# Moving the per-tile degree and surplus sums of the neighbour-maximum phase from the Vector engine to accumulating activations on the Scalar engine

A Trainium2 kernel in raw Bass, reviewed for correctness before it was run.

## The reference

~~~python
import numpy as np
import jax
import jax.numpy as jnp
def _softmax(x, axis=-1):
    return jax.nn.softmax(x, axis=axis)
def _gelu(x):
    return jax.nn.gelu(x, approximate=True)
def _silu(x):
    return jax.nn.silu(x)
def _sigmoid(x):
    return jax.nn.sigmoid(x)
def _layernorm(x, axis=-1, eps=1e-5):
    m = jnp.mean(x, axis=axis, keepdims=True)
    v = jnp.var(x, axis=axis, keepdims=True)
    return (x - m) / jnp.sqrt(v + eps)
def _scatter_add(tgt, idx, src, axis=0):
    return tgt.at[idx].add(src)
def _segment_sum(src, seg, n):
    return jax.ops.segment_sum(src, seg, n)
kernel_name = 'mk_adj_resnorm_d4_adj_128_d11013'
def setup_inputs(seed: int = 0):
    np.random.seed(seed)
    _w = jnp.asarray
    def _rec_inputs():
        import jax
        import jax.numpy as jnp
        _gk = jax.random.key(seed)
        x = -0.000929 + 1 * jax.random.normal(jax.random.fold_in(_gk, 1), (8192, 128), jnp.float32)
        _a = jax.random.bernoulli(jax.random.fold_in(_gk, 2), 0.00195312, (8192, 8192))
        _a = jnp.logical_or(_a, jnp.swapaxes(_a, -1, -2))
        _a = jnp.logical_or(_a, jnp.eye(8192, dtype=bool))
        adj = _a.astype(jnp.int32)
        return x, adj
    x, adj = _rec_inputs()
    def _L0_gnn_setup():
        import jax
        import jax.numpy as jnp
        import numpy as np
        from jax import lax
        N = 8192
        F = 128
        CHUNK = 64
        key = jax.random.key(seed)
        kx, ka = jax.random.split(key)
        X = jax.random.normal(kx, (N, F), dtype=jnp.float32)
        adj = jax.random.randint(ka, (N, N), 0, 2, dtype=jnp.int32)
        return {'X': X, 'adj': adj}
    _L0_gnn_all = _L0_gnn_setup()
    _L0_gnn_in = {k: v for k, v in _L0_gnn_all.items() if k in ()}
    del _L0_gnn_all
    def _L1_gnn_setup():
        import jax, jax.numpy as jnp
        import numpy as np
        N = 8192
        IN = 128
        OUT = 128
        THR = 0.0001
        ALPHA = 0.2
        NEG = -1000000000.0
        key = jax.random.key(seed)
        k1, k2, k3, k4 = jax.random.split(key, 4)
        inp = jax.random.normal(k1, (N, IN), jnp.float32)
        W = jax.random.normal(k2, (IN, OUT), jnp.float32) * (1.414 * np.sqrt(2.0 / (IN + OUT)))
        a = jax.random.normal(k3, (2 * OUT, 1), jnp.float32) * (1.414 * np.sqrt(2.0 / (2 * OUT + 1)))
        adj = jax.random.randint(k4, (N, N), 0, 2, jnp.int32)
        return {'input': inp, 'W': W, 'a': a, 'adj': adj, 'M': N}
    _L1_gnn_all = _L1_gnn_setup()
    _L1_gnn_in = {k: v for k, v in _L1_gnn_all.items() if k in ('W', 'a', )}
    del _L1_gnn_all
    def _L2_gnn_setup():
        import jax, jax.numpy as jnp
        import numpy as np
        N = 8192
        IN_F = 128
        OUT_F = 128
        ALPHA = 0.2
        NEG_FILL = -9000000000000000.0
        key = jax.random.key(seed)
        k_adj, k_h, k_w, k_a = jax.random.split(key, 4)
        adj = jax.random.randint(k_adj, (N, N), 0, 2, dtype=jnp.int32)
        h = jax.random.normal(k_h, (N, IN_F), dtype=jnp.float32)
        W = jax.random.normal(k_w, (IN_F, OUT_F), dtype=jnp.float32) * (2.0 / (IN_F + OUT_F)) ** 0.5
        a = jax.random.normal(k_a, (2 * OUT_F, 1), dtype=jnp.float32) * (2.0 / (2 * OUT_F + 1)) ** 0.5
        return {'adj': adj, 'h': h, 'W': W, 'a': a}
    _L2_gnn_all = _L2_gnn_setup()
    _L2_gnn_in = {k: v for k, v in _L2_gnn_all.items() if k in ('W', 'a', )}
    del _L2_gnn_all
    def _L3_gnn_setup():
        import jax, jax.numpy as jnp
        import numpy as np
        NEG_INF = -1000000000.0
        key = jax.random.key(seed)
        k1, k2, k3, k4 = jax.random.split(key, 4)
        N, Fin, Fout = (8192, 128, 128)
        h = jax.random.normal(k1, (N, Fin), dtype=jnp.float32)
        adj = jax.random.randint(k2, (N, N), 0, 2, dtype=jnp.int32)
        W = jax.random.normal(k3, (Fin, Fout), dtype=jnp.float32) * (1.0 / np.sqrt(Fin))
        a = jax.random.normal(k4, (2 * Fout,), dtype=jnp.float32) * (1.0 / np.sqrt(2 * Fout))
        return {'h': h, 'adj': adj, 'W': W, 'a': a}
    _L3_gnn_all = _L3_gnn_setup()
    _L3_gnn_in = {k: v for k, v in _L3_gnn_all.items() if k in ('W', 'a', )}
    del _L3_gnn_all
    return {
        "x": x,
        "adj": adj,
        "L1_gnn_W": _L1_gnn_in["W"],
        "L1_gnn_a": _L1_gnn_in["a"],
        "L2_gnn_W": _L2_gnn_in["W"],
        "L2_gnn_a": _L2_gnn_in["a"],
        "L3_gnn_W": _L3_gnn_in["W"],
        "L3_gnn_a": _L3_gnn_in["a"],
    }
def reference(x, adj, L1_gnn_W, L1_gnn_a, L2_gnn_W, L2_gnn_a, L3_gnn_W, L3_gnn_a):
    import jax
    import jax.numpy as jnp
    def _L0_gnn_ref(X, adj):
        import jax
        import jax.numpy as jnp
        import numpy as np
        from jax import lax
        N = 8192
        F = 128
        CHUNK = 64
        neg = jnp.finfo(X.dtype).min
        mask = adj != 0
        n, f = X.shape
        def body(_, mrows):
            vals = jnp.max(jnp.where(mrows[:, :, None], X[None, :, :], neg), axis=1)
            has_nbr = jnp.any(mrows, axis=1)
            return (None, jnp.where(has_nbr[:, None], vals, jnp.zeros((), X.dtype)))
        _, out = lax.scan(body, None, mask.reshape(n // CHUNK, CHUNK, n))
        return out.reshape(n, f)
    def _L1_gnn_ref(input, W, a, adj, M):
        import jax, jax.numpy as jnp
        import numpy as np
        N = 8192
        IN = 128
        OUT = 128
        THR = 0.0001
        ALPHA = 0.2
        NEG = -1000000000.0
        h = input @ W
        a_src = a[:OUT, 0]
        a_dst = a[OUT:, 0]
        e = jax.nn.leaky_relu((h[:M] @ a_src)[:, None] + (h @ a_dst)[None, :], negative_slope=ALPHA)
        valid = (adj[:M] > 0) & (h.sum(axis=1) != 0)[None, :]
        att = jax.nn.softmax(jnp.where(valid, e, NEG), axis=1)
        att = jnp.where(valid, att, 0.0)
        L = valid.sum(axis=1).astype(h.dtype)
        top = att.max(axis=1)
        attention = jnp.where(att >= THR, att, 0.0) * L[:, None]
        attention = jnp.where((top > THR)[:, None], attention, 0.0)
        h_prime = attention @ h
        return jax.nn.elu(h[:M] + h_prime)
    def _L2_gnn_ref(adj, h, W, a):
        import jax, jax.numpy as jnp
        import numpy as np
        N = 8192
        IN_F = 128
        OUT_F = 128
        ALPHA = 0.2
        NEG_FILL = -9000000000000000.0
        Wh = h @ W
        Wh1 = Wh @ a[:OUT_F, :]
        Wh2 = Wh @ a[OUT_F:, :]
        e = jax.nn.leaky_relu(Wh1 + Wh2.T, ALPHA)
        attention = jnp.where(adj > 0, e, jnp.float32(NEG_FILL))
        attention = jax.nn.softmax(attention, axis=1)
        h_prime = attention @ Wh
        return jax.nn.elu(h_prime)
    def _L3_gnn_ref(h, adj, W, a):
        import jax, jax.numpy as jnp
        import numpy as np
        NEG_INF = -1000000000.0
        Fout = W.shape[1]
        Wh = h @ W
        a1, a2 = (a[:Fout], a[Fout:])
        s_key = Wh @ a1
        s_qry = Wh @ a2
        e = jax.nn.leaky_relu(s_qry[:, None] + s_key[None, :], negative_slope=0.2)
        scores = jnp.where(adj > 0, e, jnp.float32(NEG_INF))
        attention = jax.nn.softmax(scores, axis=1)
        h_prime = attention @ Wh
        return jax.nn.elu(h_prime)
    x = _layernorm(x + _L0_gnn_ref(x, adj), axis=-1)
    x = _layernorm(x + _L1_gnn_ref(x, L1_gnn_W, L1_gnn_a, adj, 8192), axis=-1)
    x = _layernorm(x + _L2_gnn_ref(adj, x, L2_gnn_W, L2_gnn_a), axis=-1)
    x = _layernorm(x + _L3_gnn_ref(x, adj, L3_gnn_W, L3_gnn_a), axis=-1)
    return x
_drawn_inputs = setup_inputs
def setup_inputs(seed=0):
    import zlib
    import numpy as np
    out = dict(_drawn_inputs(seed))
    spreads = {}
    factors = {}
    for name, (base, spread) in spreads.items():
        noise = np.random.default_rng([zlib.crc32(name.encode()), seed]).standard_normal(out[name].shape)
        drawn = base * np.exp(spread * noise) if base else spread * noise
        out[name] = jnp.asarray(drawn.astype(out[name].dtype))
    for name, factor in factors.items():
        out[name] = (out[name] * factor).astype(out[name].dtype)
    return out
~~~

## The kernel before

This version passed the check below.

Parts that the change does not touch are left out, as marked.

~~~python
from contextlib import ExitStack
import concourse.bass as bass
from concourse import mybir
F32 = mybir.dt.float32
BF16 = mybir.dt.bfloat16
FP8 = mybir.dt.float8e4
I32 = mybir.dt.int32
U32 = mybir.dt.uint32
U8 = mybir.dt.uint8
U16 = mybir.dt.uint16
ALU = mybir.AluOpType
ACT = mybir.ActivationFunctionType
AXX = mybir.AxisListType.X
P = 128
N = 8192
F = 128
T = N // P
WORD = 16
WPG = P // WORD
COLS = 2 * WPG
NW = N // WORD
EXPONENT = 0x7F800000
TOP_BIT = 2.0 ** WORD
MORE = 8
DEEP = 4
SLOTS = 24
SIZES = (12, 3, 2, 2, 5)
GROUPS = len(SIZES)
FIRST = [sum(SIZES[:g]) for g in range(GROUPS)]
SURE = 2
HALF = SLOTS // 2
LATER = 2
SRT = (SLOTS + 7) // 8 * 8
CI = 512
NC = N // CI
TC = CI // P
STORE_AT = (0, 1, 3, 5)
STORES = TC * len(STORE_AT)
TRB = 8
PIECES = 4
PW = N // PIECES
HT = PW // P // TRB
COUNT_AT = {2: (0, 1), 3: (2,), 4: (3,), 5: (4,), 6: (5,), 7: (6, 7)}
BIG = 3.0e38
LOWEST_AT = 8
XQ = 4
SPLIT_BEHIND = {1: (0,), 2: (1, 2), 3: (3,)}
EPS = 1e-5
THR = 1e-4
TINY = 1e-30
QJ = T // 4
SPREAD_AT = 51
THETA_AT = 56
RATIO_AT = 8
CHAIN = 2
LN_EXP = "natural_log_exp_and_others"
STEPS_SET = "sigmoid_and_others"
WR = 8
BATCH = 8
AR = BATCH + 2
AHEAD_AT = 1
LAG = BATCH + 2
STEEP = 2.0 ** 30
EXPO_AT = 50
XW_AT = 36
NORM = 8
BEHIND = 4
WARM = 4
WARM_UP = 20
GXP = 8
WEIGHED_FIRST = 3
OWN_FIRST = tuple(range(1, T, 2))
OWN_AT = {12: 8, 24: 24, 34: 40, 46: 56}
OWN = tuple(OWN_AT.values())
# ... lines 75 to 78 left out
SPARE = []
SEMS = []
# ... lines 81 to 90 left out
class Phase:
# ... lines 92 to 96 left out
    def take(self, name):
        self.all.append(self.nc.alloc_semaphore(name=name))
# ... lines 99 to 148 left out
def neighbour_max(nc, x, adj, mask_t, x_ext, nm, deg, consts, constants):
    ident_b, ident, powers, code_no, firsts, row_no, sel, found, due, stats = consts
    nohas = found
    with ExitStack() as ctx:
        sb = lambda n, s, d: ctx.enter_context(nc.sbuf_tensor(n, s, d))
        sem = SEMS[0]
        adjb = sb("adjb", [P, PIECES, PW], I32)
        stage = sb("stage", [P, 2, T, CI], FP8)
        lone = sb("lone", [P, 2, 2, CI], FP8)
        top = sb("top", [P, 2, CI], F32)
        merged = sb("merged", [P, CI], F32)
        ring = sb("ring", [P, SLOTS, F], F32)
        xs = sb("xs", [P, 3, T, F], BF16)
        codes = sb("codes", [P, NW], F32)
        opens = sb("opens", [P, T, WPG], F32)
        top_bit = sb("top_bit", [P, 1], F32)
        keys = sb("keys", [P, NW + (DEEP - 1) * MORE], F32)
        many = sb("many", [P, MORE], F32)
        many_no = sb("many_no", [P, MORE], I32)
        many_high = sb("many_high", [P, DEEP - 1, MORE], F32)
        srt = sb("srt", [P, SRT], F32)
        bit = stats[:, 0:SRT, 1].bitcast(I32)
        base = sb("base", [P, SRT], I32)
        pad = sb("pad", [P, SRT], F32)
        junk = stats[:, :, 0]
        idx = sb("idx", [P, 2, SRT], U32)
        need = sb("need", [P, 2, 4], BF16)
        need_i = sb("need_i", [1, 2, 4], I32)
        missed = sb("missed", [P, 1], F32)
        missed_all = sb("missed_all", [P, 1], F32)
        flag = sb("flag", [P, 1], I32)
        ones = sb("ones", [P, 1], BF16)
        tp = [ctx.enter_context(nc.psum_tensor(f"tp{i}", [P, TRB, P], BF16)) for i in range(2)]
        tally = ctx.enter_context(nc.psum_tensor("tally", [P, T, COLS], F32))
        first_ps = ctx.enter_context(nc.psum_tensor("first_ps", [P, 2, CI], F32))
        sums = ctx.enter_context(nc.psum_tensor("sums", [P, 2, CI], F32))
        cnt, code_ps, before = tally[:, :, COLS - 1], tally[:, :, 0:WPG], tally[:, :, WPG:COLS - 1]
        spare_sums = tally[:, :, :].rearrange("p t c -> p (t c)")[:, 0:2 * CI].rearrange("p (a n) -> p a n", a=2)
        sums_of = lambda n, lasts: spare_sums if lasts and n > TC * 2 and n % 2 else sums[:, :, :]
        turned_ps = tp[1][:, :, :].rearrange("p a b -> p (a b)").bitcast(F32)
        need_ps = tp[1][0:1, 0, 0:8].bitcast(F32)
        high = keys[:, 0:NW]
        low_half = adjb[:, :, :].bitcast(BF16).rearrange("p h (n two) -> p h n two", two=2)[:, :, :, 0]
        constants_on_pool, constants_on_vector, again = constants(merged)
        x_in = [sem(f"x_in{k}") for k in range(XQ)]
        sel_made = sem("sel_made")
        x_copied = sem("x_copied")
        x_back = sem("x_back")
        rows_step = sem("rows_step")
        x_added = sem("x_added")
        split = sem("split")
        low_ready = sem("low_ready")
        low_in = sem("low_in")
        adj_in = [sem(f"adj_in{h}") for h in range(PIECES)]
        transposed = sem("transposed")
        evacuated = sem("evacuated")
        stage_out = [sem("stage_out0"), sem("stage_out1")]
        counted = sem("counted")
        opens_made = sem("opens_made")
        opens_free = sem("opens_free")
        cnt_used = sem("cnt_used")
        first_made = sem("first_made")
        lone_made = sem("lone_made")
        need_made = sem("need_made")
        need_summed = sem("need_summed")
        need_in = sem("need_in")
        sums_ready = sem("sums_ready")
        sums_used = sem("sums_used")
        top_turned = sem("top_turned")
        top_merged = sem("top_merged")
        top_used = sem("top_used")
        dve_step = sem("dve_step")
        side_step = sem("side_step")
        ring_step = sem("ring_step")
        idx_ready = sem("idx_ready")
        upper_free = sem("upper_free")
        lower_free = sem("lower_free")
        rest_free = sem("rest_free")
        gathered = sem("gathered")
# ... lines 228 to 239 left out
        FJ = 32
# ... lines 241 to 247 left out
        def _(sp):
            for h in range(PIECES):
                sp.dma_start(adjb[:, h, :], adj[0:P, h * PW:(h + 1) * PW]).then_inc(adj_in[h], 16)
            def rows(t):
                for h in range(PIECES):
                    hold(sp, transposed, (t - 1) * 8 + (h + 1) * HT)
                    sp.dma_start(adjb[:, h, :], adj[bass.ds(t * P, P), h * PW:(h + 1) * PW]).then_inc(adj_in[h], 16)
            for t in range(1, TC):
                for k in SPLIT_BEHIND[t]:
# ... lines 257 to 265 left out
            with sp.If(more != 0):
                with sp.Fori(0, T) as t:
                    hold(sp, fb_adj_used, t + 1)
                    sp.dma_start(fb_rows, adj[bass.ds(t * P, P), :]).then_inc(fb_adj, 16)
                    with sp.Fori(0, N // FJ) as s:
                        hold(sp, fb_step, (t * (N // FJ) + s) * 3 + 1)
# ... lines 272 to 275 left out
        def _(pool):
# ... lines 277 to 295 left out
            def gather(k, first, number, done):
                for s in range(first, first + number):
                    pool.indirect_dma_start(ring[:, s, :], None, x_ext,
                                            bass.IndirectOffsetOnAxis(ap=idx[:, k, s:s + 1], axis=0)).then_inc(done, 16)
            def report():
                extra.wait(0)
# ... lines 302 to 336 left out
            for quad in range(NC - 1):
                at = slice(quad * TC, (quad + 1) * TC)
                pool.wait_ge(rows_step, quad + 1)
                nc.gpsimd.tensor_tensor(out=nm[:, at, :], in0=nm[:, at, :], in1=x_again[:, at, :], op=ALU.add).then_inc(x_added, 1)
            pool.wait_ge(missed_ready, 1)
            nc.gpsimd.partition_all_reduce(missed_all[:, :], missed[:, :], P, bass.bass_isa.ReduceOp.max).then_inc(missed_shared, 1)
        @block.scalar
        def _(act):
            act.sem_inc(evacuated, 2)
            act.wait_ge(opens_free, 1)
            def lone_pair(p, b):
                hold(act, first_made, p + 1)
                nc.scalar.activation(lone[:, b, :, :], first_ps[:, :, :], ACT.Relu, saturate=False).then_inc(lone_made, 1)
            def phase(t, q, k, turn=True, needs=True, pairs=None, quad=None):
                if 1 <= t <= T:
                    act.wait_ge(counted, t)
                    nc.scalar.activation(opens[:, :, 1:WPG], before, ACT.Relu, bias=top_bit[:, 0:1], scale=-TOP_BIT).then_inc(opens_made, 1)
                for e in range(8):
                    if turn:
                        if k == 0 and e == 0:
                            if quad > 0:
                                act.wait_ge(stage_out[q], quad * STORES * 16)
                        hold(act, transposed, t * 8 + e + 1)
                        nc.scalar.activation(stage[:, q, e * TRB:(e + 1) * TRB, k * P:(k + 1) * P],
                                             tp[e % 2][:, :, :].bitcast(U16), ACT.Sign, saturate=False).then_inc(evacuated, 1)
                    if e == 0 and needs:
                        hold(act, need_summed, t - 1)
                        nc.scalar.activation(need_i[0:1, k % 2, :], need_ps, ACT.Copy).then_inc(need_in, 1)
                    if pairs is not None and e + 1 in pairs[1]:
                        lone_pair(pairs[0] + e + 1, (e + 1) % 2)
                    if e in STORE_AT and t >= TC:
                        store(t // TC - 1, k * len(STORE_AT) + STORE_AT.index(e))
            def store(quad, piece):
                if piece == 0:
                    act.wait_ge(evacuated, 2 + (quad + 1) * TC * 8)
                g = T // STORES
                rows = mask_t[quad, :, piece * g * CI:(piece + 1) * g * CI]
                act.dma_start(rows, stage[:, quad % 2, piece * g:(piece + 1) * g, :].rearrange("p a b -> p (a b)").bitcast(U8)).then_inc(stage_out[quad % 2], 16)
            for k in range(TC):
                phase(k, 0, k, needs=k >= 2, pairs=(-8, {8}) if k == TC - 1 else None, quad=0)
            for k in range(TC):
                phase(TC + k, 1, k, pairs=(8 * k, set(range(1, 9))), quad=0)
            for it in range(1, NC // 2):
                for q in range(2):
                    for k in range(TC):
                        phase((it * 2 + q) * TC + k, q, k, pairs=((it * 2 + q - 1) * 32 + 8 * k, set(range(1, 9))), quad=it)
            for k in range(TC):
# ... lines 384 to 386 left out
            act.wait_ge(missed_shared, 1)
            nc.scalar.activation(flag[:, :], missed_all[:, :], ACT.Copy).then_inc(flag_ready, 1)
        @block.tensor
        def _(pe):
# ... lines 391 to 472 left out
            for it in range(1, NC // 2):
                for q in range(2):
                    for k in range(TC):
                        phase((it * 2 + q) * TC + k, q, k, quad=it * 2 + q - 1)
            for k in range(TC):
                phase(T + k, 0, k, turns=False, needs=k < 2, quad=NC - 1)
            turn_top(NC - 1)
        @block.vector
        def _(dve):
            constants_on_vector(dve)
            dve.sem_inc(sums_used, 1)
            dve.sem_inc(cnt_used, 1)
            steps = Steps(dve, dve_step)
            side = Steps(dve, side_step)
            tree = Steps(dve, ring_step)
            nc.vector.memset(top[:, 0, 0:F], -BIG).then_inc(low_ready, 1)
            steps.do(nc.vector.memset(ones[:, :], 1.0))
            steps.do(nc.vector.memset(opens[:, :, :], TOP_BIT))
            nc.vector.memset(top_bit[:, :], TOP_BIT).then_inc(opens_free, 1)
            steps.do(nc.vector.memset(need[:, :, :], 0.0))
            def split_quarter(i):
                at = slice(i * T // XQ, (i + 1) * T // XQ)
                dve.wait_ge(x_in[i], 16)
                for k in range(3):
                    nc.vector.tensor_copy(xs[:, k, at, :], nm[:, at, :]).then_inc(split, 1)
                    dve.wait_ge(split, 5 * i + 2 * k + 1)
                    if k < 2:
                        nc.vector.tensor_tensor(out=nm[:, at, :], in0=nm[:, at, :], in1=xs[:, k, at, :], op=ALU.subtract).then_inc(split, 1)
                        dve.wait_ge(split, 5 * i + 2 * k + 2)
            def pair(p, n, lasts):
                sums = sums_of(n, lasts)
                if lasts and n > TC * 2:
                    hold(dve, sums_used, p + 1)
                hold(dve, sums_ready, p + 1)
                if n == 0:
                    nc.vector.tensor_copy(top[:, :, :], sums).then_inc(sums_used, 1)
                else:
                    nc.vector.tensor_tensor(out=top[:, :, :], in0=top[:, :, :], in1=sums, op=ALU.max).then_inc(sums_used, 1)
            def larger(to, first, second, number):
                tree.settle()
                return nc.vector.tensor_tensor(out=ring[:, to:to + number, :], in0=ring[:, first:first + number, :],
                                               in1=ring[:, second:second + number, :], op=ALU.max)
            def into(s, first, second):
                tree.settle()
                one = lambda i: nm[:, bass.ds(s, 1), :] if i is None else ring[:, i:i + 1, :]
                return nc.vector.tensor_tensor(out=nm[:, bass.ds(s, 1), :], in0=one(first), in1=one(second), op=ALU.max)
            def merge(quad):
                hold(dve, sums_used, (quad + 1) * (T // 2) + 1)
                nc.vector.tensor_tensor(out=merged[:, :], in0=top[:, 0, :], in1=top[:, 1, :], op=ALU.max).then_inc(top_merged, 1)
            def take_top(quad):
                hold(dve, top_turned, quad + 1)
                tiles = nm[:, bass.ds(quad * TC, TC), :].rearrange("p k f -> p (k f)")
                nc.vector.tensor_tensor(out=tiles, in0=tiles, in1=turned_ps, op=ALU.max).then_inc(top_used, 1)
            rows_done = Steps(dve, rows_step)
            def lowest_of(quad):
# ... lines 528 to 545 left out
            def phase(t, k, extracts=True, finishes=True, quad=None, tops=True):
# ... lines 547 to 550 left out
                def bits(ap):
                    return ap.bitcast(I32)
                def step(e):
                    if quad is not None:
                        pair(quad * 32 + 8 * k + e, 8 * k + e, quad == NC - 1)
                    if quad == NC - 1:
                        between(8 * k + e)
                x, y = codes[:, :], many[:, :]
                by_group = lambda ap: ap.rearrange("p (g w) -> p g w", w=WPG)
                if tops:
                    merge(quad - 1)
                if finishes:
                    hold(dve, gathered, (old + 1) * 16 * SIZES[0])
                    larger(0, 0, h // 2, h // 2).then_inc(upper_free, 1)
                if extracts:
                    hold(dve, counted, s + 1)
                    hold(dve, opens_made, s + 1)
                    steps.did(nc.vector.tensor_tensor(out=bits(by_group(high)), in0=bits(code_ps), in1=bits(opens[:, :, :]), op=ALU.bitwise_and))
                    side.did(nc.vector.tensor_scalar(junk, cnt, -1.0, 0.0, ALU.add, ALU.max))
                    side.did(nc.vector.tensor_reduce(deg[:, bass.ds(s, 1)], cnt, axis=AXX, op=ALU.add))
                if tops:
                    hold(dve, top_merged, quad)
                step(0)
                if tops:
                    take_top(quad - 1)
                if finishes:
                    hold(dve, upper_free, old + 2)
                    tree.did(larger(0, 0, h // 4, h // 4))
                if finishes:
                    tree.did(larger(0, 0, 1, 1))
                if extracts:
                    side.settle()
                    side.did(nc.vector.tensor_reduce(due[:, bass.ds(s, 1)], junk, axis=AXX, op=ALU.add))
                step(1)
                if extracts:
                    steps.settle()
                    side.settle()
                    nc.vector.tensor_tensor(out=by_group(x), in0=code_ps, in1=by_group(high), op=ALU.subtract).then_inc(cnt_used, 1)
                if finishes:
                    into(old, 0, 2).then_inc(lower_free, 1)
                if extracts:
                    hold(dve, cnt_used, s + 2)
                    steps.do(nc.vector.tensor_scalar(bits(high), bits(x), EXPONENT, None, ALU.bitwise_and))
                    steps.did(nc.vector.tensor_tensor(out=x, in0=x, in1=high, op=ALU.subtract))
                step(2)
                if extracts:
                    steps.settle()
                    steps.did(nc.vector.tensor_tensor(out=bits(x), in0=bits(x), in1=code_no[:, :], op=ALU.bitwise_or))
                    side.did(nc.vector.tensor_tensor(out=bits(high), in0=bits(high), in1=code_no[:, :], op=ALU.bitwise_or))
                    steps.settle()
                    steps.did(nc.vector.max(out=y, in_=x))
                step(3)
                if extracts:
                    steps.settle()
                    steps.did(nc.vector.tensor_scalar(many_no[:, :], bits(y), NW - 1, None, ALU.bitwise_and))
# ... lines 606 to 644 left out
                if extracts:
                    steps.settle()
                    steps.did(nc.vector.tensor_scalar(bit, bits(srt[:, :]), 23, None, ALU.logical_shift_right))
                    steps.did(nc.vector.tensor_scalar(base[:, :], bits(srt[:, :]), NW - 1, 4, ALU.bitwise_and, ALU.logical_shift_left))
                    side.did(nc.vector.tensor_scalar(pad[:, :], srt[:, :], 1.0, TOP_BIT, ALU.is_ge, ALU.mult))
                    steps.settle()
                    steps.did(nc.vector.tensor_tensor(out=base[:, :], in0=base[:, :], in1=bit, op=ALU.add))
                    nc.vector.tensor_scalar(need[:, (k + 1) % 2, 0:GROUPS - SURE], srt[:, FIRST[SURE]:FIRST[-1] + 1:SIZES[SURE]], 1.0, None, ALU.is_ge).then_inc(need_made, 1)
                    side.settle()
                    side.did(nc.vector.tensor_reduce(found[:, bass.ds(s, 1)], pad[:, 0:SLOTS], axis=AXX, op=ALU.add))
                    steps.settle()
                    nc.vector.scalar_tensor_tensor(out=idx[:, (k + 1) % 2, :], in0=pad[:, :], scalar=row_no[:, 0:1], in1=base[:, :], op0=ALU.max, op1=ALU.min).then_inc(idx_ready, 1)
            for t in range(1, TC):
                phase(t, t, finishes=t >= 3)
                for i in SPLIT_BEHIND[t]:
                    split_quarter(i)
            dve.wait_ge(low_in, 16)
            for k in range(TC):
                phase(TC + k, k, quad=0, tops=False)
            for quad in range(2, NC):
                for k in range(TC):
                    phase(quad * TC + k, k, quad=quad - 1)
            for k in range(TC):
                phase(T + k, k, extracts=k < 1, finishes=k < 3, quad=NC - 1)
            merge(NC - 1)
            take_top(NC - 1)
            dve.wait_ge(top_used, NC)
            steps.settle()
            side.settle()
            steps.did(nc.vector.scalar_tensor_tensor(out=due[:, :], in0=due[:, :], scalar=TOP_BIT, in1=found[:, :], op0=ALU.mult, op1=ALU.not_equal))
            lowest_of(NC - 1)
            rows_done.settle()
            dve.wait_ge(x_back, 16)
            last = slice(T - TC, T)
            rows_done.did(nc.vector.tensor_tensor(out=nm[:, last, :], in0=nm[:, last, :], in1=x_again[:, last, :], op=ALU.add))
            steps.do(nc.vector.scalar_tensor_tensor(out=lowest, in0=lowest, scalar=0.0, in1=deg[:, :], op0=ALU.is_le, op1=ALU.mult))
            steps.do(nc.vector.tensor_scalar(lowest, lowest, 1.0, None, ALU.min))
            steps.do(nc.vector.tensor_tensor(out=due[:, :], in0=due[:, :], in1=lowest, op=ALU.max))
            nc.vector.tensor_reduce(missed[:, :], due[:, :], axis=AXX, op=ALU.max).then_inc(missed_ready, 1)
            steps.do(nc.vector.tensor_scalar(nohas[:, :], deg[:, :], 0.0, None, ALU.is_equal))
            row_statistics()
            dve.wait_ge(flag_ready, 1)
            for q in range(2):
                dve.wait_ge(stage_out[q], NC // 2 * STORES * 16)
            more = dve.value_load(flag[0:1, 0:1], min_val=0, max_val=1)
            with dve.If(more != 0):
# ... lines 691 to 693 left out
                with dve.Fori(0, T) as t:
                    hold(dve, fb_adj, (t + 1) * 16)
                    nc.vector.tensor_scalar(lim, fb_rows, 0.0, 2.0, ALU.not_equal, ALU.mult).then_inc(nm_done, 1)
                    hold(dve, nm_done, t * 3 + 1)
                    nc.vector.tensor_scalar(lim, lim, -1.0, BIG, ALU.add, ALU.mult).then_inc(nm_done, 1)
                    nc.vector.memset(ring[:, 0, :], -BIG).then_inc(nm_done, 1)
                    hold(dve, nm_done, t * 3 + 3)
                    with dve.Fori(0, chunks) as s:
                        n = (t * chunks + s) * 3 + 1
                        hold(dve, fb_x, (t * chunks + s + 1) * 16)
                        nc.vector.tensor_tensor(
                            out=tmp.rearrange("p (j f) -> p j f", f=F), in0=xb.rearrange("p (j f) -> p j f", f=F),
                            in1=lim[:, bass.ds(s * FJ, FJ)].unsqueeze(2).to_broadcast([P, FJ, F]), op=ALU.min).then_inc(fb_step, 1)
                        hold(dve, fb_step, n + 1)
                        nc.vector.tensor_reduce(ring[:, 1, :], tmp.rearrange("p (j f) -> p f j", f=F), axis=AXX, op=ALU.max).then_inc(fb_step, 1)
                        hold(dve, fb_step, n + 2)
                        nc.vector.tensor_tensor(out=ring[:, 0, :], in0=ring[:, 0, :], in1=ring[:, 1, :], op=ALU.max).then_inc(fb_step, 1)
                        hold(dve, fb_step, n + 3)
                    nc.vector.tensor_copy(nm[:, bass.ds(t, 1), :].rearrange("p o f -> p (o f)"), ring[:, 0, :]).then_inc(fb_adj_used, 1)
                    hold(dve, fb_adj_used, t + 2)
                rows_done.did(nc.vector.tensor_scalar(lowest, nohas[:, :], -1.0, 1.0, ALU.mult, ALU.add))
# ... lines 715 to 719 left out
def attention_layer(nc, layer, W, a_src, a_dst, mask_t, X, nohas, stats, rstd, ident, lastrow, dest, out=None):
    cut, fresh = layer == 1, layer <= 2
    with ExitStack() as ctx:
        sb = lambda n, s, d: ctx.enter_context(nc.sbuf_tensor(f"{n}_{layer}", s, d))
# ... lines 724 to 727 left out
        XT = sb("XT", [P, N], F32)
        GX = sb("GX", [P, T, F], F32)
# ... lines 730 to 733 left out
        D = sb("D", [P, 2], F32)
        nb = sb("nb", [P, 3], F32)
        E = sb("E", [P, T], F32)
        G = sb("G", [P, T], F32)
# ... lines 738 to 754 left out
        banks = [ctx.enter_context(nc.psum_tensor(f"bank{i}_{layer}", [P, 512], F32)) for i in range(8)]
# ... lines 756 to 760 left out
        with ExitStack() as pctx:
            psem = lambda n: SEMS[0](f"{n}_{layer}")
            psb = lambda n, s: pctx.enter_context(nc.sbuf_tensor(f"{n}_{layer}", s, F32))
            WT, A3, U3, sdh = psb("WT", [P, F]), psb("A3", [P, 3]), psb("U3", [P, 3]), psb("sdh", [P, T, 3])
            if cut:
                zcol = psb("zcol", [P, T])
                B = pctx.enter_context(nc.sbuf_tensor("B_1", [P, T], F32))
                low = pctx.enter_context(nc.sbuf_tensor("low_1", [P, 1], F32))
                rest = pctx.enter_context(nc.sbuf_tensor("rest_1", [P, T], F32))
# ... lines 770 to 776 left out
            NG = T // 4
# ... lines 778 to 786 left out
            def _(pool):
                pool.wait_ge(dm_sb, 1)
                nc.gpsimd.partition_all_reduce(D[:, 0:1 + cut], dm[:, 0:1 + cut], P, bass.bass_isa.ReduceOp.max).then_inc(d_all, 1)
            @block.tensor
            def _(pe):
# ... lines 792 to 833 left out
            def _(act):
                nc.scalar.preload_act_table_set(LN_EXP)
                if fresh:
                    act.wait_ge(eps_made, 1)
                    nc.scalar.activation(rstd[:, :], stats[:, :, 1], ACT.Ln, bias=epsc[:, 0:1]).then_inc(rstd_made, 1)
                    act.wait_ge(rstd_made, 1)
                    nc.scalar.activation(rstd[:, :], rstd[:, :], ACT.Exp, scale=-0.5).then_inc(rstd_made, 1)
                for g in range(NG):
                    act.wait_ge(tr, g + 1)
                    nc.scalar.activation(XT[:, g * CI:(g + 1) * CI], banks[g % 4][:, :], ACT.Copy).then_inc(ev, 1)
                act.wait_ge(nb_sb, 1)
                nc.scalar.activation(E[:, :], sdh[:, :, 1], ACT.Exp, bias=nb[:, 0:1], scale=0.8).then_inc(egb, 1)
                nc.scalar.activation(G[:, :], sdh[:, :, 1], ACT.Exp, bias=nb[:, 1:2], scale=0.2).then_inc(egb, 1)
                if cut:
                    nc.scalar.activation(B[:, :], sdh[:, :, 1], ACT.Exp, bias=nb[:, 2:3]).then_inc(egb, 1)
                    nc.scalar.activation(qcol[:, :], zcol[:, :], ACT.Exp, scale=-0.8).then_inc(egb, 1)
            @block.vector
            def _(dve):
# ... lines 852 to 884 left out
                if cut:
# ... lines 886 to 888 left out
                    s.do(nc.vector.tensor_tensor(out=dm[:, 1:2], in0=dm[:, 1:2], in1=low[:, :], op=ALU.max))
                nc.vector.tensor_reduce(dm[:, 0:1], sdh[:, :, 1], axis=AXX, op=ALU.max).then_inc(dm_sb, 1)
                dve.wait_ge(d_all, 1)
                for k, r in enumerate((-0.8, -0.2, -1.0)):
# ... lines 893 to 985 left out
        PO = CI // 2
# ... lines 987 to 1021 left out
        if cut:
            @block.gpsimd
            def _(pool):
                chain_steps = Tally(pool, chain)
                def next_parts(c):
                    nc.gpsimd.tensor_copy(now[:, :, :], colparts[:, bass.ds(c * TC, TC), :]).then_inc(now_made, 1)
                def next_rowq(c):
                    nc.gpsimd.tensor_copy(rowq[:, :, :], qz[:, bass.ds(c * TC, TC), :]).then_inc(rowq_made, 1)
                next_rowq(0)
                next_parts(0)
                def chunk(c, b):
# ... lines 1033 to 1041 left out
                    hold(pool, post_used, c + 1)
                    nc.gpsimd.tensor_copy(xt[:, :], XT[:, bass.ds(c * CI, CI)]).then_inc(xt_made, 1)
                with pool.Fori(0, NC // 2) as it:
                    chunk(it * 2, 0)
                    chunk(it * 2 + 1, 1)
        else:
            @block.gpsimd
            def _(pool):
                def for_lone(c, b):
                    nc.gpsimd.tensor_tensor(out=lone_part[:, b, :, :], in0=mean_w[:, :].unsqueeze(1).to_broadcast([P, TC, F]),
                                            in1=nohas[:, bass.ds(c * TC, TC)].unsqueeze(2).to_broadcast([P, TC, F]), op=ALU.mult).then_inc(lone_made, 1)
                for b in range(2):
                    for_lone(b, b)
# ... lines 1055 to 1059 left out
        def _(pe):
            def row_terms(c):
                if cut and (not isinstance(c, int) or c > 0):
                    hold(pe, th_done, c)
                nc.tensor.matmul(row_bank[:, :], Urep[:, :], XT[:, bass.ds(c * CI, CI)], start=True, stop=True).then_inc(z_ps, 1)
            def turn_parts(c):
                if not isinstance(c, int) or c > 0:
# ... lines 1067 to 1165 left out
        def _(act):
            def take(c, b):
                hold(act, w_used, WR + (c + 1) * T)
                hold(act, num_used, c + 1)
                nc.scalar.activation(num[:, :], acc[b][:, :], ACT.Copy).then_inc(num_ready, 1)
            def expo(c):
                hold(act, mn_done, c + 1)
                nc.scalar.activation(ex, ex, ACT.Exp).then_inc(ex_done, 1)
            def spread(c):
                hold(act, mv_made, (c + 1) * TC)
                nc.scalar.activation(rs[:, :], mv[:, :, 1], ACT.Ln, bias=epsc[:, 0:1]).then_inc(rs_made, 1)
                hold(act, rs_made, c * 2 + 1)
                nc.scalar.activation(rs[:, :], rs[:, :], ACT.Exp, scale=-0.5).then_inc(rs_made, 1)
            def chunk(c, b, first):
                hold(act, q_used, c + 1)
                hold(act, z_ps, c + 1)
                nc.scalar.activation(z[:, b, :], banks[7][:, :], ACT.Relu, bias=D[:, 0:1]).then_inc(z_made, 1)
                hold(act, z_made, c + 1)
                nc.scalar.activation(qb[:, b, :], z[:, b, :], ACT.Exp, scale=-0.8).then_inc(q_ready, 1)
# ... lines 1185 to 1188 left out
            def row_values(c, b):
                hold(act, parts_turned, c + 1)
                nc.scalar.activation(parts[0:3, :], parts_ps[:, :], ACT.Copy).then_inc(parts_made, 1)
                hold(act, q_used, c + 1)
                hold(act, z_ps, c + 1)
                nc.scalar.activation(qb[:, b, :], row_bank[:, :], ACT.Relu, bias=D[:, 0:1]).then_inc(z_made, 1)
                hold(act, z_made, c + 1)
                nc.scalar.activation(qb[:, b, :], qb[:, b, :], ACT.Exp, scale=-0.8).then_inc(q_ready, 1)
            def take_xw(c):
                hold(act, post_ps, c + 1)
                nc.scalar.activation(hp[:, :, :].rearrange("p k f -> p (k f)"), xw[:, :], ACT.Copy).then_inc(xw_made, 1)
            def limits(c, b, expo_of=None):
                nc.scalar.preload_act_table_set(STEPS_SET)
                slots = 0
                for j in range(T):
# ... lines 1204 to 1212 left out
                    hold(act, lifted, act_tiles_before(c, j) + 1)
                    nc.scalar.activation(above[:, j % AR, :], lift_ps[lift_bank(c, j)][:, :], ACT.Sigmoid, bias=offset[:, j:j + 1], saturate=False).then_inc(g_made, 1)
                if slots:
                    above_free.wait(slots)
                hold(act, g_used, AR + (c + 1) * T)
                hold(act, num_used, max(c, 1) if isinstance(c, int) else c)
                nc.scalar.activation(den7[:, :], banks[4][:, :], ACT.Copy).then_inc(den_sb, 1)
                nc.scalar.preload_act_table_set(LN_EXP)
                hold(act, den_turned, c + 1)
                hold(act, ratio_made, c + 1)
                nc.scalar.activation(den3[:, :, :].rearrange("p k n -> p (k n)"), den_ps, ACT.Copy).then_inc(den_taken, 1)
                hold(act, den_taken, c + 1)
                hold(act, rowq_made, c + 1)
                nc.scalar.activation(bsum[:, :], den3[:, :, 0], ACT.Copy, scale=THR, bias=TINY).then_inc(bsum_made, 1)
                hold(act, bsum_made, c + 1)
                for k in range(TC):
                    nc.scalar.activation(logs[:, k:k + 1], den3[:, k, 1:2], ACT.Ln, bias=bsum[:, k:k + 1], scale=rowq[:, k, 0:1]).then_inc(ln_done, 1)
                hold(act, ln_done, (c + 1) * TC)
                for k in range(TC):
                    nc.scalar.activation(over[:, k:k + 1], logs[:, k:k + 1], ACT.Relu, bias=rowq[:, k, 1:2], scale=-4.0).then_inc(over_made, 1)
                nc.scalar.activation(part8[:, :], logs[:, :], ACT.Copy, scale=0.8).then_inc(over_made, 1)
                hold(act, over_made, (c + 1) * (TC + 1))
                for k in range(TC):
                    nc.scalar.activation(limit[:, k:k + 1], over[:, k:k + 1], ACT.Exp, bias=part8[:, k:k + 1], scale=-0.8).then_inc(limit_made, 1)
                hold(act, theta_turned, c + 1)
                nc.scalar.activation(theta[:, b, :], theta_ps[:, :], ACT.Copy).then_inc(th_done, 1)
            def cut_chunk(c, b, first):
                if first:
# ... lines 1241 to 1267 left out
        def _(dve):
# ... lines 1269 to 1350 left out
            def chunk(c, b, first, last_chunk=False):
# ... lines 1352 to 1356 left out
                if cut:
# ... lines 1358 to 1369 left out
                    for j in range(T):
# ... lines 1371 to 1376 left out
                        nc.vector.scalar_tensor_tensor(out=w[:, j % WR, :], in0=q, scalar=E[:, j:j + 1], in1=u[:, j % 4, :],
                                                       op0=ALU.max, op1=ALU.mult).then_inc(w_made, 1)
                        if j in OWN_AT and not last_chunk:
                            own_mask(c + 1, 1 - b, OWN_AT[j])
# ... lines 1381 to 1384 left out
                else:
                    for j in range(T):
# ... lines 1387 to 1391 left out
                        nc.vector.scalar_tensor_tensor(out=w[:, j % WR, :], in0=q, scalar=E[:, j:j + 1], in1=m[:, b, j, :],
                                                       op0=ALU.max, op1=ALU.mult).then_inc(w_made, 1)
                        if j == 24 and not first:
                            post(c - 1, 1 - b)
# ... lines 1396 to 1409 left out
def program(nc, x, adj, W1, a1, W2, a2, W3, a3, out):
    mask_t = nc.dram_tensor("mask_t", [NC, P, T * CI], U8, kind="Internal").ap()
    x_ext = nc.dram_tensor("x_ext", [N + P, F], F32, kind="Internal").ap()
    with ExitStack() as ctx:
        SPARE[:] = [ctx.enter_context(nc.semaphore("spare"))]
        sb = lambda n, s, d: ctx.enter_context(nc.sbuf_tensor(n, s, d))
        X = sb("X", [P, T, F], F32)
# ... lines 1417 to 1423 left out
        with Phase(nc), ExitStack() as c0:
            sb0 = lambda n, s, d: c0.enter_context(nc.sbuf_tensor(n, s, d))
# ... lines 1426 to 1484 left out
_INS = ["x", "adj", "L1_gnn_W", "L1_gnn_a", "L2_gnn_W", "L2_gnn_a", "L3_gnn_W", "L3_gnn_a"]
def kernel(**inputs):
# ... lines 1487 to 1491 left out
    for name in _INS:
# ... lines 1493 to 1496 left out
        args.append(nc.dram_tensor(f"in_{name}", a.shape, mybir.dt.from_np(a.dtype), kind="ExternalInput").ap())
    out = nc.dram_tensor("out", (N, F), F32, kind="ExternalOutput").ap()
# ... lines 1499 to 1502 left out
~~~

## The change

The change relieves the Vector engine, which does most of the work in the neighbour-maximum phase. For each row tile it drops the three Vector instructions that summed `cnt` into `deg` and summed `max(cnt - 1, 0)` into `due`. Two Scalar-engine activations over `cnt` replace them, a Copy and then a Relu with bias -1, each delivering its row sum through `accum_out`. A new semaphore `counts_kept` orders the two activations and tells the Vector engine at the end that all 64 columns of `deg` and `due` are complete.

~~~diff
--- before.py
+++ after.py
@@ -170,8 +170,9 @@
         bit = stats[:, 0:SRT, 1].bitcast(I32)
         base = sb("base", [P, SRT], I32)
         pad = sb("pad", [P, SRT], F32)
         junk = stats[:, :, 0]
+        minus_one = sb("minus_one", [P, 1], F32)
         idx = sb("idx", [P, 2, SRT], U32)
         need = sb("need", [P, 2, 4], BF16)
         need_i = sb("need_i", [1, 2, 4], I32)
         missed = sb("missed", [P, 1], F32)
@@ -205,8 +206,9 @@
         stage_out = [sem("stage_out0"), sem("stage_out1")]
         counted = sem("counted")
         opens_made = sem("opens_made")
         opens_free = sem("opens_free")
+        counts_kept = sem("counts_kept")
         cnt_used = sem("cnt_used")
         first_made = sem("first_made")
         lone_made = sem("lone_made")
         need_made = sem("need_made")
@@ -361,8 +363,12 @@
                                              tp[e % 2][:, :, :].bitcast(U16), ACT.Sign, saturate=False).then_inc(evacuated, 1)
                     if e == 0 and needs:
                         hold(act, need_summed, t - 1)
                         nc.scalar.activation(need_i[0:1, k % 2, :], need_ps, ACT.Copy).then_inc(need_in, 1)
+                    if e == 0 and 1 <= t <= T:
+                        nc.scalar.activation(cnt, cnt, ACT.Copy, accum_out=deg[:, t - 1:t]).then_inc(counts_kept, 1)
+                        act.wait_ge(counts_kept, 2 * t - 1)
+                        nc.scalar.activation(cnt, cnt, ACT.Relu, bias=minus_one[:, 0:1], accum_out=due[:, t - 1:t]).then_inc(counts_kept, 1)
                     if pairs is not None and e + 1 in pairs[1]:
                         lone_pair(pairs[0] + e + 1, (e + 1) % 2)
                     if e in STORE_AT and t >= TC:
                         store(t // TC - 1, k * len(STORE_AT) + STORE_AT.index(e))
@@ -487,8 +493,9 @@
             tree = Steps(dve, ring_step)
             nc.vector.memset(top[:, 0, 0:F], -BIG).then_inc(low_ready, 1)
             steps.do(nc.vector.memset(ones[:, :], 1.0))
             steps.do(nc.vector.memset(opens[:, :, :], TOP_BIT))
+            steps.do(nc.vector.memset(minus_one[:, :], -1.0))
             nc.vector.memset(top_bit[:, :], TOP_BIT).then_inc(opens_free, 1)
             steps.do(nc.vector.memset(need[:, :, :], 0.0))
             def split_quarter(i):
                 at = slice(i * T // XQ, (i + 1) * T // XQ)
@@ -565,10 +572,8 @@
                 if extracts:
                     hold(dve, counted, s + 1)
                     hold(dve, opens_made, s + 1)
                     steps.did(nc.vector.tensor_tensor(out=bits(by_group(high)), in0=bits(code_ps), in1=bits(opens[:, :, :]), op=ALU.bitwise_and))
-                    side.did(nc.vector.tensor_scalar(junk, cnt, -1.0, 0.0, ALU.add, ALU.max))
-                    side.did(nc.vector.tensor_reduce(deg[:, bass.ds(s, 1)], cnt, axis=AXX, op=ALU.add))
                 if tops:
                     hold(dve, top_merged, quad)
                 step(0)
                 if tops:
@@ -577,11 +582,8 @@
                     hold(dve, upper_free, old + 2)
                     tree.did(larger(0, 0, h // 4, h // 4))
                 if finishes:
                     tree.did(larger(0, 0, 1, 1))
-                if extracts:
-                    side.settle()
-                    side.did(nc.vector.tensor_reduce(due[:, bass.ds(s, 1)], junk, axis=AXX, op=ALU.add))
                 step(1)
                 if extracts:
                     steps.settle()
                     side.settle()
@@ -668,8 +670,9 @@
                 phase(T + k, k, extracts=k < 1, finishes=k < 3, quad=NC - 1)
             merge(NC - 1)
             take_top(NC - 1)
             dve.wait_ge(top_used, NC)
+            dve.wait_ge(counts_kept, 2 * T)
             steps.settle()
             side.settle()
             steps.did(nc.vector.scalar_tensor_tensor(out=due[:, :], in0=due[:, :], scalar=TOP_BIT, in1=found[:, :], op0=ALU.mult, op1=ALU.not_equal))
             lowest_of(NC - 1)
~~~

## The check

The check is the build for the chip, then a run in the instruction-level simulator with its race detector on. The run must end, and the outputs must be finite and agree with the reference within bounds. The ways it can end:

A. it passes
B. a data race: two accesses to the same memory (SBUF, PSUM or DRAM) that nothing orders, a PSUM bank conflict among them
C. a semaphore race: a wait that different increments can meet, or an increment or clear that is not ordered with a wait and can change what the wait sees
D. deadlock or hang: instructions wait on each other for ever, whether the build finds the cycle, the simulator stops, or the run times out
E. NaN or inf turns up in an output or on the way
F. wrong values: finite, but they differ from the reference by more than the check allows
G. a read of memory that was never written or still holds another tile's data, or an access out of bounds
H. the build refuses the kernel: no space, an operand or instruction that the hardware rules do not allow, or a check of the builder such as low-precision accumulation
I. the chip stops the program with an error

## The review, before the run

**Who touches `tally` now (highest risk).** `tally` is [128, 64, 16] fp32, 4096 bytes per partition, so two PSUM banks. `code_ps` is columns 0–7, `before` is 8–14 and `cnt` is 15. Every one of these strided views crosses both banks on all partitions.

Before the change the order was closed:
- The Scalar engine read `before` and raised `opens_made`.
- The Vector engine held on `opens_made`, then did all of its reads.
- It settled `side` before the subtract that raises `cnt_used`, and `cnt_used` frees the tile.

After the change the Scalar engine returns to the tally after raising `opens_made`. It runs `nc.scalar.activation(cnt, cnt, ACT.Copy, ...)` and then the in-place Relu. Both read and write PSUM.

**Scalar against Vector.** Once `opens_made` reaches s+1, the Vector engine reads `code_ps` in the `bitwise_and`, and again in the subtract that raises `cnt_used`. Between `opens_made` and the `cnt` activations, the Scalar engine waits only on `transposed`, `need_summed` and, in some trips, `stage_out`. None of these follows the Vector reads of this tile. In the other direction, the Vector engine does not look at `counts_kept` until the final `dve.wait_ge(counts_kept, 2 * T)`.

So a Scalar write and a Vector read of the same two banks are unordered on each of the 64 trips. The bytes are disjoint, but the Trainium skill's page "PSUM — Partial Sum Buffer" makes bank and quadrant the unit of conflict, Scalar against Vector included.

The overlap is also likely in time. For t = 1..3 there are no `pair` calls between the two Vector reads (`quad` is None). The subtract therefore follows the AND almost directly, roughly while the Scalar engine finishes one 1024-element Sign and starts on `cnt`.

**Scalar against Tensor.** Tile t is counted into the same `tally` from e = 2 of phase t (`COUNT_AT`). The release for this is `cnt_used`, which only the Vector engine raises and which, for t = 1..3, no longer covers the accesses to `cnt`. The PE code is unchanged.

What remains is indirect. Evacuation e = 1 follows the `cnt` activations in Scalar order, but evacuation e = 0 precedes them. Group 0 may need only e = 0. From t = 4 on, `lone_made` for the next pair also follows the `cnt` activations and would order PE. For t = 1..3 that help is absent, so if group 0 needs only e = 0, it may overwrite `cnt` bytes that the Copy or Relu still uses. The PE waits are not shown, so this second race is possible rather than certain.

**Semaphore counts.** `counts_kept` rises by 2 for each t in 1..64, 128 in total, which equals `2 * T`. `act.wait_ge(counts_kept, 2 * t - 1)` waits for exactly this trip's Copy before the Relu reads its output. Phase t = T still runs the block. No deadlock is visible, because the new waits depend only on Scalar progress.

**`deg` and `due`.** Each column is written once. The Vector engine reads them after the wait for 128. Safe in the code shown.

**`minus_one`.** It is written with `steps.do` before the `top_bit` memset raises `opens_free`, and the Scalar engine waits for that at its start. Safe.

**Numerics.** Copy leaves `cnt` unchanged. Relu(cnt - 1) equals the old add and max. The sums are small integers in fp32, so they are exact. The next tile's count overwrites the clobbered `cnt`.

**Build.** The bias is a [P, 1] fp32 operand like `top_bit`. The PSUM output is fp32, and a strided view over two banks was already used for `before`. SBUF is nearly full, but the new tile needs only 4 bytes per partition. One semaphore is added.

**Least trusted place:** the two in-place activations on `cnt`, which share banks with the `code_ps` reads and, for t = 1..3, have no edge to the Vector reads or to the `cnt_used` release. The repair is to hold `cnt_used` back until `counts_kept` reaches 2(s+1), and to keep the Vector reads of `code_ps` and the Scalar accesses to `cnt` apart.

Chances: A 14%, B 76%, C 1%, D 1%, E 1%, F 2%, G 1%, H 3%, I 1%.

Forecast: B.

## The result

The version failed with a data race.

~~~text
PsumBankConflict: PSUM bank conflict (core 0): Activation READ(tally) and the earlier DVE READ(tally) both use PSUM bank 2, partitions 0-31, and nothing orders them: the earlier instruction is DVE instruction #15 and engine Activation is only synchronized with DVE instructions through #12. Two engines may not access one 2048-byte PSUM bank within the same 32-partition quadrant at the same time, reads included and whether or not their bytes overlap (here partitions 0-127 on DVE and 0-127 on Activation): the bank is one single-ported RAM per partition and the hardware does not arbitrate. On trn2 the NEFF runs to completion and NRT reports TRAINIUM_NC_ERROR_TYPE_PSUM_COLLISION (NRT_EXEC_COMPLETED_WITH_ERR, code 1004), a colliding read can return corrupted data and a colliding Activation or DVE write is mostly dropped; measured for every pairing of a PE write, an Activation read or write and a DVE read or write in one block, clean across quadrants and across banks. Order the two with a semaphore wait, or put them on different banks. (neuron-cc's scheduler fences such pairs, in a pass concourse does not run; Tile serializes the accesses to each PSUM bank.)
Prior Instruction I-19290 : DVE TensorTensor wait:S[dve_step]>=5 out=[dt.float32@codes_set:[[512, 128], [1, 512]]] in=[dt.float32@tally_set:[[1024, 128], [16, 64], [1, 8]], dt.float32@keys_set:[[536, 128], [1, 512]]] op=AluOpType.subtract  update:S[cnt_used]++1
Current Instruction I-1070 : ACT Activation out=[dt.float32@tally_set+15:[[1024, 128], [16, 64]], dt.float32@deg_set:[[64, 128], [1, 1]]] in=[dt.float32@tally_set+15:[[1024, 128], [16, 64]], 0, 1, 0] func=ActivationFunctionType.Copy  update:S[counts_kept]++1
~~~

## The repair

A later version passed the same check. Against the failing version:

~~~diff
--- before.py
+++ after.py
@@ -346,34 +346,33 @@
         def _(act):
             act.sem_inc(evacuated, 2)
             act.wait_ge(opens_free, 1)
             def lone_pair(p, b):
                 hold(act, first_made, p + 1)
                 nc.scalar.activation(lone[:, b, :, :], first_ps[:, :, :], ACT.Relu, saturate=False).then_inc(lone_made, 1)
             def phase(t, q, k, turn=True, needs=True, pairs=None, quad=None):
                 if 1 <= t <= T:
                     act.wait_ge(counted, t)
+                    nc.scalar.activation(cnt, cnt, ACT.Copy, accum_out=deg[:, t - 1:t]).then_inc(counts_kept, 1)
+                    act.wait_ge(counts_kept, 2 * t - 1)
+                    nc.scalar.activation(cnt, cnt, ACT.Relu, bias=minus_one[:, 0:1], accum_out=due[:, t - 1:t]).then_inc(counts_kept, 1)
                     nc.scalar.activation(opens[:, :, 1:WPG], before, ACT.Relu, bias=top_bit[:, 0:1], scale=-TOP_BIT).then_inc(opens_made, 1)
                 for e in range(8):
                     if turn:
                         if k == 0 and e == 0:
                             if quad > 0:
                                 act.wait_ge(stage_out[q], quad * STORES * 16)
                         hold(act, transposed, t * 8 + e + 1)
                         nc.scalar.activation(stage[:, q, e * TRB:(e + 1) * TRB, k * P:(k + 1) * P],
                                              tp[e % 2][:, :, :].bitcast(U16), ACT.Sign, saturate=False).then_inc(evacuated, 1)
                     if e == 0 and needs:
                         hold(act, need_summed, t - 1)
                         nc.scalar.activation(need_i[0:1, k % 2, :], need_ps, ACT.Copy).then_inc(need_in, 1)
-                    if e == 0 and 1 <= t <= T:
-                        nc.scalar.activation(cnt, cnt, ACT.Copy, accum_out=deg[:, t - 1:t]).then_inc(counts_kept, 1)
-                        act.wait_ge(counts_kept, 2 * t - 1)
-                        nc.scalar.activation(cnt, cnt, ACT.Relu, bias=minus_one[:, 0:1], accum_out=due[:, t - 1:t]).then_inc(counts_kept, 1)
                     if pairs is not None and e + 1 in pairs[1]:
                         lone_pair(pairs[0] + e + 1, (e + 1) % 2)
                     if e in STORE_AT and t >= TC:
                         store(t // TC - 1, k * len(STORE_AT) + STORE_AT.index(e))
             def store(quad, piece):
                 if piece == 0:
                     act.wait_ge(evacuated, 2 + (quad + 1) * TC * 8)
                 g = T // STORES
                 rows = mask_t[quad, :, piece * g * CI:(piece + 1) * g * CI]
~~~

## Which parts matter

Each of these was run through the same check:

- only the part of the repair at lines 355 to 355 (from `nc.scalar.activation(opens[:, :, 1:WPG], before, ACT.Relu, bias=top_bi`) of the failing version: failed with a data race, as before
- only the part of the repair at lines 367 to 370 (from `if e == 0 and 1 <= t <= T:`) of the failing version: deadlocked ("DeadlockException: Deadlock detected! / simulate(): machine quiescent with 7 timeline(s) still parked — deadlock: /   core 0 I-1045: parked on SemWait { wait: SyncWait { sync_type: semaphore, id: 149, ant_name: Some("missed_ready"), wait_mode: sem_ge_imm, wait_value: Some(1), wait_reg: None }, receive_overhead_ns: 35 }")

## Why

**The fault.** `tally` is [128, 64, 16] fp32, or 4096 bytes per partition, so it fills two PSUM banks on all partitions. `code_ps` is columns 0–7, `before` is columns 8–14 and `cnt` is column 15. All three are strided views through both banks, so disjoint columns do not keep two engines apart.

In the code shown, the handover of a counted tile from Scalar to Vector is `opens_made`. The Scalar engine raises it on the activation that reads `before`. The Vector engine holds on it (`hold(dve, opens_made, s + 1)`) and then reads `code_ps` twice: in the `bitwise_and`, and in the subtract that raises `cnt_used`.

The change put two more Scalar accesses to the same banks after that handover, in the `if e == 0 and 1 <= t <= T:` block. Between raising `opens_made` and reaching that block, the Scalar engine waits only on `transposed`, on `need_summed` where `needs` is true, and on `stage_out` when k is 0 and `quad` is above 0. Nothing there waits for the Vector reads of this tile. The Vector engine looks at `counts_kept` only once, after its last row tile.

**How the message comes about.** The activation's accumulator goes to `deg_set` with no offset, which is column t - 1 = 0, so the trip is t = 1. The Vector instruction is the subtract, since it updates `cnt_used`. Its wait `dve_step>=5` fits the first tile: the memsets of `ones`, `opens`, `minus_one` and `need`, then the AND.

The number 12 fits too. Counting back from the subtract as #15, the AND is #14, the `need` memset #13 and the `top_bit` memset #12. The last of these raises `opens_free`, which the Scalar engine waited for at its start. For k = 1 `needs` is false, so no later Vector instruction reaches the Scalar engine by that route.

The pair reported is read against read: the Copy's read of `cnt` against the subtract's read of `code_ps`, in bank 2. By the same order the AND and the Relu are exposed as well, but the run stopped at one pair.

**The repair.** The same two activations and their wait are moved ahead of the activation that raises `opens_made`. All three Scalar accesses to the tile now come before that increment, and both Vector reads come after the hold on it. `cnt_used` is raised later still, so it again covers every read and write of the tile, the new ones included. This is a real order and a cure, not a way of silencing the check. The arithmetic and the counts of `counts_kept` are unchanged.

**The parts.** The repair is a move, and neither half stands alone.
- With only the insertion, the late pair is still in place behind `opens_made`, and the run failed with the data race as before.
- With only the removal, nothing raises `counts_kept`. In Vector code `dve.wait_ge(counts_kept, 2 * T)` stands before the `tensor_reduce` that raises `missed_ready`. The Vector engine therefore stops at 0 of 128. The timeline named in the message waits on `missed_ready`, as the printed `pool.wait_ge(missed_ready, 1)` does.

The lines for `minus_one`, the `counts_kept` semaphore and the final Vector wait are the same in the failing and the passing versions, so they did not cause the race.

**Not settled.** The failing run does not show whether the Tensor engine's next count also raced with the late activations. The passing run shows only that no such race remains. The time the move costs is not shown.

## On a chip

It can do harm on trn2: the Trainium skill's page "PSUM — Partial Sum Buffer" states that Scalar and Vector accesses to one bank and quadrant at the same moment, reads included, are not arbitrated, end with status 1004, and mostly return wrong data to colliding readers or drop colliding writes, though a write that met only a read landed intact. Here that could spoil `deg`, `due` or the extracted codes, but only on trips where the two accesses really overlap, and no chip run is shown.

## The review in hindsight

The review chose the right letter and named the place. The deciding step was to treat the bank, not the column, as the unit of conflict, and then to list every wait between `opens_made` and the `cnt` activations: "None of these follows the Vector reads of this tile." It also picked out t = 1..3 as the trips where the two meet early, and the reported trip is t = 1.

It described the conflict as "a Scalar write and a Vector read". The tool reported the Copy's read first, so a read against a read was already enough.

The proposed repair is looser than it needed to be. Holding `cnt_used` back would not by itself cover the AND, and "keep the Vector reads of `code_ps` and the Scalar accesses to `cnt` apart" names no edge. The edge was already there: moving the two activations ahead of the one that raises `opens_made` orders both Vector reads and restores `cnt_used` as the release. The run neither confirms nor refutes the suspected Tensor-engine race.

## What to carry to other kernels

When work on a PSUM tensor moves from one engine to another, look up which semaphore hands that tensor's banks over, and check that the moved instructions stand on the right side of it. Between two engines, disjoint columns in one bank and quadrant are no protection, and two reads conflict as well as a read and a write. A release semaphore such as `cnt_used` covers a moved access only if an ordered path still leads from that access to the increment. Placing the access before an existing handover can supply both orders without a new wait.
